# Binarised 3x3 convolution with group norm: splitting the window row copies among the Scalar, Vector and GpSimd engines

A Trainium2 kernel in raw Bass, reviewed for correctness before it was run.

## The reference

~~~python
import numpy as np
import jax
import jax.numpy as jnp
def _softmax(x, axis=-1):
    return jax.nn.softmax(x, axis=axis)
def _gelu(x):
    return jax.nn.gelu(x, approximate=True)
def _silu(x):
    return jax.nn.silu(x)
def _sigmoid(x):
    return jax.nn.sigmoid(x)
def _layernorm(x, axis=-1, eps=1e-5):
    m = jnp.mean(x, axis=axis, keepdims=True)
    v = jnp.var(x, axis=axis, keepdims=True)
    return (x - m) / jnp.sqrt(v + eps)
def _scatter_add(tgt, idx, src, axis=0):
    return tgt.at[idx].add(src)
def _segment_sum(src, seg, n):
    return jax.ops.segment_sum(src, seg, n)
kernel_name = 'mk_conv_preact_d1_conv_nchw32_f22e5e'
def setup_inputs(seed: int = 0):
    np.random.seed(seed)
    _w = jnp.asarray
    def _rec_inputs():
        import jax
        import jax.numpy as jnp
        _gk = jax.random.key(seed)
        x = -9.26e-05 + 0.9999 * jax.random.normal(jax.random.fold_in(_gk, 1), (8, 32, 384, 384), jnp.float32)
        return x
    x = _rec_inputs()
    def _L0_conv_setup():
        import jax, jax.numpy as jnp
        import numpy as np
        from jax import lax
        def ste_sign(t):
            return t + lax.stop_gradient(jnp.sign(t) - t)
        key = jax.random.key(seed)
        kx, kw = jax.random.split(key)
        x = jax.random.normal(kx, (8, 32, 384, 384), dtype=jnp.float32)
        W = jax.random.normal(kw, (32, 32, 3, 3), dtype=jnp.float32)
        return {'x': x, 'W': W}
    _L0_conv_all = _L0_conv_setup()
    _L0_conv_in = {k: v for k, v in _L0_conv_all.items() if k in ('W', )}
    del _L0_conv_all
    return {
        "x": x,
        "L0_conv_W": _L0_conv_in["W"],
    }
def reference(x, L0_conv_W):
    import jax
    import jax.numpy as jnp
    def _L0_conv_ref(x, W):
        import jax, jax.numpy as jnp
        import numpy as np
        from jax import lax
        def ste_sign(t):
            return t + lax.stop_gradient(jnp.sign(t) - t)
        xb = ste_sign(x)
        wb = ste_sign(W)
        out = lax.conv_general_dilated(xb, wb, window_strides=(1, 1), padding=[(1, 1), (1, 1)], dimension_numbers=('NCHW', 'OIHW', 'NCHW'))
        return out
    def _gn(v, G=16, eps=1e-5):
        B_, C_, H_, W_ = v.shape
        g = v.reshape(B_, G, C_ // G, H_, W_)
        m = jnp.mean(g, axis=(2, 3, 4), keepdims=True)
        s = jnp.var(g, axis=(2, 3, 4), keepdims=True)
        return ((g - m) / jnp.sqrt(s + eps)).reshape(v.shape)
    def _ln_c(v, eps=1e-6):
        m = jnp.mean(v, axis=1, keepdims=True)
        s = jnp.var(v, axis=1, keepdims=True)
        return (v - m) / jnp.sqrt(s + eps)
    def _ln_t(v, eps=1e-5):
        m = jnp.mean(v, axis=-1, keepdims=True)
        s = jnp.var(v, axis=-1, keepdims=True)
        return (v - m) / jnp.sqrt(s + eps)
    def _to_tokens(v):
        B_, C_, H_, W_ = v.shape
        return v.reshape(B_, C_, H_ * W_).transpose(0, 2, 1)
    def _from_tokens(t, like):
        B_, C_, H_, W_ = like.shape
        return t.transpose(0, 2, 1).reshape(B_, C_, H_, W_)
    x = x + _L0_conv_ref(_gn(x), L0_conv_W)
    return x
_drawn_inputs = setup_inputs
def setup_inputs(seed=0):
    import zlib
    import numpy as np
    out = dict(_drawn_inputs(seed))
    spreads = {}
    factors = {}
    for name, (base, spread) in spreads.items():
        noise = np.random.default_rng([zlib.crc32(name.encode()), seed]).standard_normal(out[name].shape)
        drawn = base * np.exp(spread * noise) if base else spread * noise
        out[name] = jnp.asarray(drawn.astype(out[name].dtype))
    for name, factor in factors.items():
        out[name] = (out[name] * factor).astype(out[name].dtype)
    return out
~~~

## The kernel before

This version passed the check below.

~~~python
from contextlib import ExitStack
import numpy as np
import concourse.bass as bass
from concourse import mybir
BATCH, CH, H, W = 8, 32, 384, 384
GROUP_CH = 2
TAPS = 3
ROWS = 128 // CH
BLOCKS = 4
CHUNKS = H // (ROWS * BLOCKS)
FREE = BLOCKS * W
TOTAL = BATCH * CHUNKS
UNROLL = 4
GROUPS = CHUNKS // UNROLL
RING = 32
RING_GROUPS = RING // UNROLL
LOAD_LAG = 2
WINDOWS = UNROLL
SETS = 2
BANK = 512
PITCH = W + 4
TILE = 64
MEAN_AT = 2
WINDOW_ROWS = ((0, 1, 2, -1), (4, 1, 2, 3))
OUT_ROWS = ((0, 1), (2, 3))
def build(nc, x, weights, same_group, out):
    F32, BF16, I32 = mybir.dt.float32, mybir.dt.bfloat16, mybir.dt.int32
    ACT, ALU, AX = mybir.ActivationFunctionType, mybir.AluOpType, mybir.AxisListType
    with ExitStack() as stack:
        sbuf = lambda name, shape, dt: stack.enter_context(nc.sbuf_tensor(name, shape, dt))
        sem = lambda name: stack.enter_context(nc.semaphore(name))
        ring = sbuf("ring", [128, RING, FREE], F32)
        win_a = sbuf("win_a", [128, WINDOWS * BLOCKS, PITCH], BF16)
        win_b = sbuf("win_b", [128, WINDOWS * BLOCKS, PITCH], BF16)
        raw_weights = sbuf("raw_weights", [128, 2 * TAPS * TILE], F32)
        sign_weights = sbuf("sign_weights", [128, 2 * TAPS * TILE], BF16)
        group_matrix = sbuf("group_matrix", [128, 128], F32)
        chunk_sums = sbuf("chunk_sums", [128, CHUNKS], F32)
        image_sum = sbuf("image_sum", [128, 1], F32)
        minus_mean = sbuf("minus_mean", [128, 1], F32)
        psum = [stack.enter_context(nc.psum_tensor(f"psum_{s}", [128, BLOCKS, BANK], F32)) for s in range(SETS)]
        loaded = [sem(f"loaded_{d}") for d in range(UNROLL)]
        stored = [sem(f"stored_{d}") for d in range(UNROLL)]
        constants_in = sem("constants_in")
        weights_signed = sem("weights_signed")
        windows_zeroed = sem("windows_zeroed")
        summed = sem("summed")
        image_summed = sem("image_summed")
        group_summed = sem("group_summed")
        mean_taken = sem("mean_taken")
        signed = sem("signed")
        rows_copied = sem("rows_copied")
        windows_ready = sem("windows_ready")
        convolved = sem("convolved")
        added = sem("added")
        block = stack.enter_context(nc.Block())
        @block.sync
        def _(sp):
            def load(group, d, slot_group):
                sp.dma_start(ring[:, slot_group * UNROLL + d, :], x[group * UNROLL + d]).then_inc(loaded[d], 16)
            sp.dma_start(raw_weights[:], weights).then_inc(constants_in, 16)
            sp.dma_start(group_matrix[:], same_group).then_inc(constants_in, 16)
            def standing_alone(*waits):
                counts = [(semaphore, sp.to_reg(count)) for semaphore, count in waits]
                sp.wait_ge(constants_in, 32)
                for semaphore, count in counts:
                    sp.wait_ge(semaphore, count)
            def store(group, d):
                sp.dma_start(out[group * UNROLL + d],
                             ring[:, (group % RING_GROUPS) * UNROLL + d, :]).then_inc(stored[d], 16)
            def reload(group, d):
                standing_alone((stored[d], group * 16 + 16), (loaded[d], (group + RING_GROUPS) * 16))
                load(group + RING_GROUPS, d, group % RING_GROUPS)
            for d in range(UNROLL):
                load(0, d, 0)
            with sp.Fori(1, RING_GROUPS) as group:
                for d in range(UNROLL):
                    standing_alone((loaded[d], group * 16))
                    load(group, d, group)
            refills = BATCH * GROUPS - RING_GROUPS
            for d in range(UNROLL):
                sp.wait_ge(added, d + SETS + 1)
                store(0, d)
                if d >= LOAD_LAG:
                    sp.wait_ge(stored[d - LOAD_LAG], 16)
                    sp.wait_ge(loaded[d - LOAD_LAG], RING_GROUPS * 16)
                    load(RING_GROUPS, d - LOAD_LAG, 0)
            with sp.Fori(1, refills) as group:
                for d in range(UNROLL):
                    standing_alone((added, group * UNROLL + (d + SETS + 1)))
                    store(group, d)
                    if d >= LOAD_LAG:
                        reload(group, d - LOAD_LAG)
                    else:
                        reload(group - 1, d - LOAD_LAG + UNROLL)
            for d in range(UNROLL - LOAD_LAG, UNROLL):
                sp.wait_ge(stored[d], refills * 16)
                sp.wait_ge(loaded[d], (BATCH * GROUPS - 1) * 16)
                load(BATCH * GROUPS - 1, d, (refills - 1) % RING_GROUPS)
            with sp.Fori(refills, BATCH * GROUPS) as group:
                for d in range(UNROLL):
                    standing_alone((added, group * UNROLL + (d + SETS + 1)), (stored[d], group * 16))
                    store(group, d)
            for d in range(UNROLL):
                sp.wait_ge(stored[d], BATCH * GROUPS * 16)
        @block.vector
        def _(dve):
            def chunk_sum(group, column_group, d):
                dve.wait_ge(loaded[d], group * 16 + 16)
                nc.vector.tensor_reduce(chunk_sums[:, bass.ds(column_group * UNROLL + d, 1)],
                                        ring[:, (group % RING_GROUPS) * UNROLL + d, :],
                                        AX.X, ALU.add).then_inc(summed, 1)
            def image_total(image):
                dve.wait_ge(summed, (image + 1) * CHUNKS)
                nc.vector.tensor_reduce(image_sum[:], chunk_sums[:], AX.X, ALU.add).then_inc(image_summed, 1)
            def add(group, d):
                n = group * UNROLL + d
                slot = ring[:, (group % RING_GROUPS) * UNROLL + d, :].rearrange("p (k w) -> p k w", k=BLOCKS)
                dve.wait_ge(convolved, n + WINDOWS + 1)
                nc.vector.tensor_tensor(slot, psum[d % SETS][:, :, 0:W], slot, ALU.add).then_inc(added, 1)
            def image(b, sum_next, sum_after):
                with dve.Fori(0, GROUPS - 1) as g:
                    for d in range(UNROLL):
                        add(b * GROUPS + g, d)
                        if sum_next:
                            chunk_sum((b + 1) * GROUPS + g + 1, g + 1, d)
                if sum_next:
                    image_total(b + 1)
                    dve.wait_ge(image_summed, b + 2)
                for d in range(UNROLL):
                    add(b * GROUPS + (GROUPS - 1), d)
                    if sum_after:
                        chunk_sum((b + 2) * GROUPS, 0, d)
            dve.sem_inc(added, SETS)
            with dve.Fori(0, GROUPS) as g:
                for d in range(UNROLL):
                    chunk_sum(g, g, d)
            image_total(0)
            dve.wait_ge(image_summed, 1)
            for d in range(UNROLL):
                chunk_sum(GROUPS, 0, d)
            with dve.Fori(0, BATCH - 2) as b:
                image(b, True, True)
            image(BATCH - 2, True, False)
            image(BATCH - 1, False, False)
        @block.scalar
        def _(act):
            act.wait_ge(constants_in, 32)
            nc.scalar.activation(sign_weights[:], raw_weights[:], ACT.Sign).then_inc(weights_signed, 1)
            act.wait_ge(windows_zeroed, 1)
            with act.Fori(0, BATCH) as b:
                act.wait_ge(signed, b * CHUNKS)
                act.wait_ge(group_summed, b + 1)
                nc.scalar.activation(minus_mean[:], psum[0][:, 0, 0:1], ACT.Copy,
                                     scale=-1.0 / (GROUP_CH * H * W)).then_inc(mean_taken, 1)
                act.wait_ge(mean_taken, b + 1)
                with act.Fori(0, GROUPS) as g:
                    for d in range(UNROLL):
                        n = (b * GROUPS + g) * UNROLL + d
                        act.wait_ge(convolved, n + 1)
                        slot = ring[:, ((b * GROUPS + g) % RING_GROUPS) * UNROLL + d, :]
                        nc.scalar.activation(win_b[:, d * BLOCKS:(d + 1) * BLOCKS, 1:1 + W],
                                             slot.rearrange("p (k w) -> p k w", k=BLOCKS),
                                             ACT.Sign, bias=minus_mean[:]).then_inc(signed, 1)
        @block.gpsimd
        def _(pool):
            SLOTS = WINDOWS * BLOCKS
            a, b_ = win_a[:].bitcast(I32), win_b[:].bitcast(I32)
            r0, r3, most = slice(0, CH), slice(3 * CH, 4 * CH), slice(0, 3 * CH)
            nc.gpsimd.memset(b_, 0)
            nc.gpsimd.memset(a, 0).then_inc(windows_zeroed, 1)
            def standing_alone(*waits):
                counts = [(semaphore, pool.to_reg(count)) for semaphore, count in waits]
                pool.wait_ge(windows_zeroed, 1)
                for semaphore, count in counts:
                    pool.wait_ge(semaphore, count)
            def windows(group, first, last):
                for d in range(UNROLL):
                    n = group * UNROLL + d
                    k, end = d * BLOCKS, (d + 1) * BLOCKS
                    standing_alone((signed, n + 1), (convolved, n + WINDOWS - 2))
                    nc.gpsimd.tensor_copy(a[most, k:end], b_[most, k:end]).then_inc(rows_copied, 1)
                    if d < UNROLL - 1:
                        nc.gpsimd.tensor_copy(a[r3, k + 1:end + 1], b_[r3, k:end])
                    else:
                        nc.gpsimd.tensor_copy(a[r3, k + 1:end], b_[r3, k:end - 1])
                        if last:
                            nc.gpsimd.memset(a[r3, 0:1], 0)
                        else:
                            nc.gpsimd.tensor_copy(a[r3, 0:1], b_[r3, end - 1:end])
                    standing_alone((rows_copied, n + 1))
                    if d > 0:
                        nc.gpsimd.tensor_copy(b_[r0, k - 1:end - 1], a[r0, k:end]).then_inc(windows_ready, 1)
                    else:
                        nc.gpsimd.tensor_copy(b_[r0, k:end - 1], a[r0, k + 1:end])
                        if not first:
                            nc.gpsimd.tensor_copy(b_[r0, SLOTS - 1:SLOTS], a[r0, 0:1]).then_inc(windows_ready, 1)
                if last:
                    nc.gpsimd.memset(b_[r0, SLOTS - 1:SLOTS], 0).then_inc(windows_ready, 1)
            with pool.Fori(0, BATCH) as b:
                windows(b * GROUPS, True, False)
                with pool.Fori(1, GROUPS - 1) as g:
                    windows(b * GROUPS + g, False, False)
                windows(b * GROUPS + (GROUPS - 1), False, True)
        @block.tensor
        def _(pe):
            def group_sum(image):
                pe.wait_ge(image_summed, image + 1)
                nc.tensor.matmul(psum[0][:, 0, 0:1], group_matrix[:], image_sum[:],
                                 start=True, stop=True).then_inc(group_summed, 1)
                pe.wait_ge(mean_taken, image + 1)
            def convolve(group, d):
                n = group * UNROLL + d
                pe.wait_ge(windows_ready, n + 1)
                for k in range(BLOCKS):
                    for dx in range(TAPS):
                        for tile, window in enumerate((win_a, win_b)):
                            at = (tile * TAPS + dx) * TILE
                            done = nc.tensor.matmul(
                                psum[d % SETS][tile * TILE:(tile + 1) * TILE, k, 0:W],
                                sign_weights[:, at:at + TILE], window[:, d * BLOCKS + k, dx:dx + W],
                                start=(dx == 0), stop=(dx == TAPS - 1))
                done.then_inc(convolved, 1)
            def image(b, mean_next):
                with pe.Fori(0, GROUPS - 1) as g:
                    for d in range(UNROLL):
                        pe.wait_ge(added, (b * GROUPS + g) * UNROLL + d + 1)
                        convolve(b * GROUPS + g, d)
                for d in range(UNROLL):
                    last = b * GROUPS + (GROUPS - 1)
                    pe.wait_ge(added, last * UNROLL + d + 1)
                    if mean_next and d == MEAN_AT:
                        group_sum(b + 1)
                    convolve(last, d)
            pe.sem_inc(convolved, WINDOWS)
            pe.wait_ge(constants_in, 32)
            pe.wait_ge(weights_signed, 1)
            group_sum(0)
            with pe.Fori(0, BATCH - 1) as b:
                image(b, True)
            image(BATCH - 1, False)
def kernel(x, L0_conv_W):
    import concourse.bacc as bacc
    from concourse.bass_utils import run_bass_kernel_spmd
    xs = np.asarray(x).reshape(BATCH, CH, CHUNKS, BLOCKS, ROWS, W).transpose(0, 2, 4, 1, 3, 5)
    xs = np.ascontiguousarray(xs).reshape(TOTAL, 128, FREE)
    w = np.asarray(L0_conv_W)
    ws = np.zeros((ROWS, CH, 2, TAPS, 2, CH), w.dtype)
    for tile in range(2):
        for i, row in enumerate(WINDOW_ROWS[tile]):
            for o, out_row in enumerate(OUT_ROWS[tile]):
                dy = row - out_row + TAPS // 2
                if 0 <= dy < TAPS:
                    ws[i, :, tile, :, o, :] = w[:, :, dy, :].transpose(1, 2, 0)
    ws = ws.reshape(128, 2 * TAPS * TILE)
    group = (np.arange(128) % CH) // GROUP_CH
    same = (group[:, None] == group[None, :]).astype(np.float32)
    nc = bacc.Bacc("TRN2", target_bir_lowering=False, num_devices=1, dynamic_dma_scratch_size=1024)
    F32 = mybir.dt.float32
    x_in = nc.dram_tensor("x_chunks", xs.shape, F32, kind="ExternalInput").ap()
    w_in = nc.dram_tensor("weights", ws.shape, F32, kind="ExternalInput").ap()
    g_in = nc.dram_tensor("same_group", same.shape, F32, kind="ExternalInput").ap()
    o_out = nc.dram_tensor("out_chunks", xs.shape, F32, kind="ExternalOutput").ap()
    build(nc, x_in, w_in, g_in, o_out)
    result = run_bass_kernel_spmd(nc, [{"x_chunks": xs, "weights": ws, "same_group": same}], core_ids=[0])
    o = np.asarray(result.results[0]["out_chunks"]).reshape(BATCH, CHUNKS, ROWS, CH, BLOCKS, W)
    return np.ascontiguousarray(o.transpose(0, 3, 1, 4, 2, 5)).reshape(BATCH, CH, H, W)
~~~

## The change

The change takes most of the window building off GpSimd. The Scalar engine copies rows 0 to 2 of each signed chunk from `win_b` to `win_a`, GpSimd keeps only the row above, and the Vector engine writes the row below, running three chunks ahead of its additions. `windows_ready` is split into `row_above_ready` and `row_below_ready`, and the weight signing moves onto `signed`, which shifts the later counts by one. Whole-window copies on Scalar and GpSimd now use fp32 views of the bf16 pairs.

~~~diff
--- before.py
+++ after.py
@@ -15,8 +15,9 @@
 RING = 32
 RING_GROUPS = RING // UNROLL
 LOAD_LAG = 2
 WINDOWS = UNROLL
+LEAD = 3
 SETS = 2
 BANK = 512
 PITCH = W + 4
 TILE = 64
@@ -41,19 +42,22 @@
         psum = [stack.enter_context(nc.psum_tensor(f"psum_{s}", [128, BLOCKS, BANK], F32)) for s in range(SETS)]
         loaded = [sem(f"loaded_{d}") for d in range(UNROLL)]
         stored = [sem(f"stored_{d}") for d in range(UNROLL)]
         constants_in = sem("constants_in")
-        weights_signed = sem("weights_signed")
         windows_zeroed = sem("windows_zeroed")
         summed = sem("summed")
         image_summed = sem("image_summed")
         group_summed = sem("group_summed")
         mean_taken = sem("mean_taken")
         signed = sem("signed")
         rows_copied = sem("rows_copied")
-        windows_ready = sem("windows_ready")
+        row_above_ready = sem("row_above_ready")
+        row_below_ready = sem("row_below_ready")
         convolved = sem("convolved")
         added = sem("added")
+        words_a, words_b = win_a[:].bitcast(F32), win_b[:].bitcast(F32)
+        r0, r3, most = slice(0, CH), slice(3 * CH, 4 * CH), slice(0, 3 * CH)
+        SLOTS = WINDOWS * BLOCKS
         block = stack.enter_context(nc.Block())
         @block.sync
         def _(sp):
             def load(group, d, slot_group):
@@ -117,18 +121,40 @@
                 n = group * UNROLL + d
                 slot = ring[:, (group % RING_GROUPS) * UNROLL + d, :].rearrange("p (k w) -> p k w", k=BLOCKS)
                 dve.wait_ge(convolved, n + WINDOWS + 1)
                 nc.vector.tensor_tensor(slot, psum[d % SETS][:, :, 0:W], slot, ALU.add).then_inc(added, 1)
+            def rows_below(group, d, above=True):
+                n = group * UNROLL + d
+                k, end = d * BLOCKS, (d + 1) * BLOCKS
+                dve.wait_ge(rows_copied, n + 1)
+                if d > 0:
+                    nc.vector.tensor_copy(win_b[r0, k - 1:end - 1], win_a[r0, k:end]).then_inc(row_below_ready, 1)
+                else:
+                    if above:
+                        nc.vector.tensor_copy(win_b[r0, SLOTS - 1:SLOTS], win_a[r0, 0:1]).then_inc(row_below_ready, 1)
+                    nc.vector.tensor_copy(win_b[r0, k:end - 1], win_a[r0, k + 1:end])
+            def below_image():
+                nc.vector.memset(win_b[r0, SLOTS - 1:SLOTS], 0).then_inc(row_below_ready, 1)
             def image(b, sum_next, sum_after):
+                for d in range(LEAD):
+                    rows_below(b * GROUPS, d, above=False)
                 with dve.Fori(0, GROUPS - 1) as g:
                     for d in range(UNROLL):
+                        if d + LEAD < UNROLL:
+                            rows_below(b * GROUPS + g, d + LEAD)
+                        else:
+                            rows_below(b * GROUPS + g + 1, d + LEAD - UNROLL)
                         add(b * GROUPS + g, d)
                         if sum_next:
                             chunk_sum((b + 1) * GROUPS + g + 1, g + 1, d)
                 if sum_next:
                     image_total(b + 1)
                     dve.wait_ge(image_summed, b + 2)
                 for d in range(UNROLL):
+                    if d + LEAD < UNROLL:
+                        rows_below(b * GROUPS + (GROUPS - 1), d + LEAD)
+                    elif d + LEAD == UNROLL:
+                        below_image()
                     add(b * GROUPS + (GROUPS - 1), d)
                     if sum_after:
                         chunk_sum((b + 2) * GROUPS, 0, d)
             dve.sem_inc(added, SETS)
@@ -145,12 +171,12 @@
             image(BATCH - 1, False, False)
         @block.scalar
         def _(act):
             act.wait_ge(constants_in, 32)
-            nc.scalar.activation(sign_weights[:], raw_weights[:], ACT.Sign).then_inc(weights_signed, 1)
+            nc.scalar.activation(sign_weights[:], raw_weights[:], ACT.Sign).then_inc(signed, 1)
             act.wait_ge(windows_zeroed, 1)
             with act.Fori(0, BATCH) as b:
-                act.wait_ge(signed, b * CHUNKS)
+                act.wait_ge(signed, b * CHUNKS + 1)
                 act.wait_ge(group_summed, b + 1)
                 nc.scalar.activation(minus_mean[:], psum[0][:, 0, 0:1], ACT.Copy,
                                      scale=-1.0 / (GROUP_CH * H * W)).then_inc(mean_taken, 1)
                 act.wait_ge(mean_taken, b + 1)
@@ -161,48 +187,37 @@
                         slot = ring[:, ((b * GROUPS + g) % RING_GROUPS) * UNROLL + d, :]
                         nc.scalar.activation(win_b[:, d * BLOCKS:(d + 1) * BLOCKS, 1:1 + W],
                                              slot.rearrange("p (k w) -> p k w", k=BLOCKS),
                                              ACT.Sign, bias=minus_mean[:]).then_inc(signed, 1)
+                        act.wait_ge(signed, n + 2)
+                        nc.scalar.copy(words_a[most, d * BLOCKS:(d + 1) * BLOCKS],
+                                       words_b[most, d * BLOCKS:(d + 1) * BLOCKS]).then_inc(rows_copied, 1)
         @block.gpsimd
         def _(pool):
-            SLOTS = WINDOWS * BLOCKS
-            a, b_ = win_a[:].bitcast(I32), win_b[:].bitcast(I32)
-            r0, r3, most = slice(0, CH), slice(3 * CH, 4 * CH), slice(0, 3 * CH)
-            nc.gpsimd.memset(b_, 0)
-            nc.gpsimd.memset(a, 0).then_inc(windows_zeroed, 1)
+            nc.gpsimd.memset(words_b, 0)
+            nc.gpsimd.memset(words_a, 0).then_inc(windows_zeroed, 1)
             def standing_alone(*waits):
                 counts = [(semaphore, pool.to_reg(count)) for semaphore, count in waits]
                 pool.wait_ge(windows_zeroed, 1)
                 for semaphore, count in counts:
                     pool.wait_ge(semaphore, count)
-            def windows(group, first, last):
+            def rows_above(group, last):
                 for d in range(UNROLL):
                     n = group * UNROLL + d
                     k, end = d * BLOCKS, (d + 1) * BLOCKS
-                    standing_alone((signed, n + 1), (convolved, n + WINDOWS - 2))
-                    nc.gpsimd.tensor_copy(a[most, k:end], b_[most, k:end]).then_inc(rows_copied, 1)
+                    standing_alone((signed, n + 2), (convolved, n + WINDOWS - 2))
                     if d < UNROLL - 1:
-                        nc.gpsimd.tensor_copy(a[r3, k + 1:end + 1], b_[r3, k:end])
+                        nc.gpsimd.tensor_copy(words_a[r3, k + 1:end + 1], words_b[r3, k:end]).then_inc(row_above_ready, 1)
                     else:
-                        nc.gpsimd.tensor_copy(a[r3, k + 1:end], b_[r3, k:end - 1])
                         if last:
-                            nc.gpsimd.memset(a[r3, 0:1], 0)
+                            nc.gpsimd.memset(words_a[r3, 0:1], 0)
                         else:
-                            nc.gpsimd.tensor_copy(a[r3, 0:1], b_[r3, end - 1:end])
-                    standing_alone((rows_copied, n + 1))
-                    if d > 0:
-                        nc.gpsimd.tensor_copy(b_[r0, k - 1:end - 1], a[r0, k:end]).then_inc(windows_ready, 1)
-                    else:
-                        nc.gpsimd.tensor_copy(b_[r0, k:end - 1], a[r0, k + 1:end])
-                        if not first:
-                            nc.gpsimd.tensor_copy(b_[r0, SLOTS - 1:SLOTS], a[r0, 0:1]).then_inc(windows_ready, 1)
-                if last:
-                    nc.gpsimd.memset(b_[r0, SLOTS - 1:SLOTS], 0).then_inc(windows_ready, 1)
+                            nc.gpsimd.tensor_copy(words_a[r3, 0:1], words_b[r3, end - 1:end])
+                        nc.gpsimd.tensor_copy(words_a[r3, k + 1:end], words_b[r3, k:end - 1]).then_inc(row_above_ready, 1)
             with pool.Fori(0, BATCH) as b:
-                windows(b * GROUPS, True, False)
-                with pool.Fori(1, GROUPS - 1) as g:
-                    windows(b * GROUPS + g, False, False)
-                windows(b * GROUPS + (GROUPS - 1), False, True)
+                with pool.Fori(0, GROUPS - 1) as g:
+                    rows_above(b * GROUPS + g, False)
+                rows_above(b * GROUPS + (GROUPS - 1), True)
         @block.tensor
         def _(pe):
             def group_sum(image):
                 pe.wait_ge(image_summed, image + 1)
@@ -210,9 +225,10 @@
                                  start=True, stop=True).then_inc(group_summed, 1)
                 pe.wait_ge(mean_taken, image + 1)
             def convolve(group, d):
                 n = group * UNROLL + d
-                pe.wait_ge(windows_ready, n + 1)
+                pe.wait_ge(row_above_ready, n + 1)
+                pe.wait_ge(row_below_ready, n + 1)
                 for k in range(BLOCKS):
                     for dx in range(TAPS):
                         for tile, window in enumerate((win_a, win_b)):
                             at = (tile * TAPS + dx) * TILE
@@ -233,9 +249,9 @@
                         group_sum(b + 1)
                     convolve(last, d)
             pe.sem_inc(convolved, WINDOWS)
             pe.wait_ge(constants_in, 32)
-            pe.wait_ge(weights_signed, 1)
+            pe.wait_ge(signed, 1)
             group_sum(0)
             with pe.Fori(0, BATCH - 1) as b:
                 image(b, True)
             image(BATCH - 1, False)
~~~

## The check

The check is the build for the chip, then a run in the instruction-level simulator with its race detector on. The run must end, and the outputs must be finite and agree with the reference within bounds. The ways it can end:

A. it passes
B. a data race: two accesses to the same memory (SBUF, PSUM or DRAM) that nothing orders, a PSUM bank conflict among them
C. a semaphore race: a wait that different increments can meet, or an increment or clear that is not ordered with a wait and can change what the wait sees
D. deadlock or hang: instructions wait on each other for ever, whether the build finds the cycle, the simulator stops, or the run times out
E. NaN or inf turns up in an output or on the way
F. wrong values: finite, but they differ from the reference by more than the check allows
G. a read of memory that was never written or still holds another tile's data, or an access out of bounds
H. the build refuses the kernel: no space, an operand or instruction that the hardware rules do not allow, or a check of the builder such as low-precision accumulation
I. the chip stops the program with an error

## The review, before the run

**`win_b`.** Sign of chunk n overwrites its slot after `act.wait_ge(convolved, n + 1)`. With four initial credits, this means convolution n-4 is finished. That convolution had waited for both ready semaphores, so GpSimd's reads of `r3` and Vector's writes of `r0` for that slot are finished too. The Scalar copy follows `act.wait_ge(signed, n + 2)`, where the extra one is the weight signing. Vector replaces `r0` only after `dve.wait_ge(rows_copied, n + 1)`, so copies n-1 and n have already read the original row 0. GpSimd reads only partitions 96–127, which Vector never touches.

**`win_a`.** Scalar writes partitions 0–95 and GpSimd writes 96–127. GpSimd writes one block into the next chunk's slot and waits for `convolved` at `n + WINDOWS - 2`, so convolution n-3, the last user of that slot, is done. Vector's reads of `r0` finish before convolution n, which precedes Scalar's next copy into the slot. Safe.

**`row_below_ready`.** In each image, chunk 0 gives no increment (`above=False`), chunks 1–23 give one each, and `below_image` gives one, for 24 in all. Chunk n becomes ready when chunk n+1 supplies its row.

The place that looks weakest is `d == 0`, where the increment sits on the first copy and the copy to `win_b[r0, k:end - 1]` has none. The increment releases only chunk n-1, which needs just block 15. Chunk n waits for the `d == 1` increment, issued later on the same in-order engine. The earlier version already relied on a later increment covering an earlier GpSimd copy.

**`row_above_ready`.** There is one increment per chunk. At `d == 3` the unsignalled write to `a[r3, 0:1]` comes before the signalled copy. The first image starts from the zeroed window, and later images from the `last` memset.

**Vector order and deadlock.** Before `add(n)`, Vector waits for copy n+3. That needs sign n+3 and hence convolution n-1, which `add(n-1)` already awaited. Convolution n needs only the row below from n+1.

At an image's end, `rows_below` for chunk 23 precedes `add(20)`, and `below_image` precedes `add(21)`. The tensor engine takes the mean before chunk 22, after `add(20)`. Scalar can then compute the mean, for which the tensor engine waits, and afterwards sign the next image while convolutions 22 and 23 run. The next image's first three `rows_below` need only convolutions 20–22. No cycle.

**`signed`.** Only Scalar increments it. Scalar's `b * CHUNKS + 1`, GpSimd's `n + 2` and the tensor engine's `1` all carry the offset.

**PSUM, ring, stores.** These are unchanged. The in-place addition still follows the sign's read, through `signed`, GpSimd, `row_above_ready` and `convolved`. The mean uses `psum[0]` after `add(20)` freed it.

**Shapes and initialisation.** Each row is 388 bf16, or 194 words, and starts on a 4-byte boundary. Both windows are zeroed before any sign. The chain to Vector passes through Scalar's wait for `windows_zeroed`. No Vector instruction has two SBUF tensor inputs.

**Numerics: the place deserving least trust.** `nc.scalar.copy` copies the packed pairs as fp32 words. A pair such as 0x3F80BF80 is an ordinary finite value, and copying it at scale 1 is exact.

Word 192 holds column 384 in its low half and zero padding in its high half, giving 0x00003F80 or 0x0000BF80, both fp32 subnormals. A flush there would lose the last image column for every row copied as words and corrupt outputs at columns 382 and 383. The Trainium skill's "ScalarE activation tables" page reports bitwise agreement with its fp32 evaluation steps on subnormals for the functions tested. It does not name Copy among them. Plain fp32 evaluation in the simulator also keeps them. No pair forms a NaN or infinity, since the high half is only ±1 or 0.

Chances: A 81%, B 6%, C 2%, D 2%, E 1%, F 5%, G 1%, H 1%, I 1%.

Forecast: A

## The result

The version passed the check.

## Which parts matter

Each of these was run through the same check:

- the change without its part at lines 121 to 131 (from `def image(b, sum_next, sum_after):`) of the kernel before: deadlocked ("DeadlockException: Deadlock detected! / simulate(): machine quiescent with 42 timeline(s) still parked — deadlock: /   core 0 I-1098: parked on SemWait { wait: SyncWait { sync_type: semaphore, id: 118, ant_name: Some("convolved"), wait_mode: sem_ge_reg, wait_value: None, wait_reg: Some("Pool_tmp_1093") }, receive_overhead_ns: 35 }")

## Why

The version passed, so under the simulator and its race detector the orders below held. One run with a part left out bears on one of them. The broken variants named here are not run unless stated otherwise.

**Supply of the row below.** `row_below_ready` is raised only by Vector. With 24 chunks per image, `above=False` suppresses the increment for chunk 0, chunks 1 to 23 give one each, and `below_image` gives the 24th. That matches `pe.wait_ge(row_below_ready, n + 1)` across images. Without the suppression there would be one increment too many per image, and a convolution could start before its row arrived. Without `below_image` the last chunk of the first image would wait for ever.

The run without the new code in `image` shows what these calls carry. With no call to `rows_below` or `below_image`, nothing raises `row_below_ready`.

In the tensor engine's order, `convolve` for chunk 0 first waits on `row_above_ready`. It then waits on `row_below_ready`, and only afterwards issues `done.then_inc(convolved, 1)`. In GpSimd's order, each chunk waits for `convolved` at `n + WINDOWS - 2` before its copies. `convolved` starts with four credits, so chunks 0, 1 and 2 pass at 2, 3 and 4, and chunk 3 needs 5. GpSimd therefore waits for the tensor engine, which waits for an increment that no engine issues. The tool text names the `convolved` wait with a Pool register; that this is chunk 3 comes from the count, not from the text.

**Vector's own order.** `rows_below` for chunk n+3 stands before `add(n)`. It needs copy n+3, and so convolution n-1, which the preceding `add` already awaited. Convolution n needs the row from chunk n+1, which is already written. If Vector copied the row from chunk n+1 only after `add(n)`, that addition would wait for a convolution whose row Vector had still to write.

**Reuse of `win_b`.** Scalar copies row 0 to `win_a` before Vector replaces it, because of `dve.wait_ge(rows_copied, n + 1)`. The next sign into the slot waits for the convolution four chunks back. The increment at `d == 0` releases only the preceding chunk. The unsignalled copy into `win_b[r0, k:end - 1]` comes before the signalled copy at `d == 1`, whose increment releases the `d == 0` chunk.

**Shifted counts.** The weight signing is the first increment of `signed`, and only Scalar raises that semaphore. GpSimd's `n + 2` and `act.wait_ge(signed, n + 2)` account for it. An `n + 1` left in either place would allow a read of `win_b` before that chunk's sign had finished.

**Word copies.** Word 192 holds column 384 and a zero, an fp32 subnormal whenever the sign is nonzero. Flushing it would remove the last image column from rows copied this way and disturb outputs at columns 382 and 383. Agreement within bounds fits with the simulator keeping these bits. The bounds are not printed and no run isolates this copy, so the pass does not prove bitwise preservation.

The evidence also does not show which waits have slack; only one part was removed.

## On a chip

The pass leaves open whether a chip keeps the subnormal words through `nc.scalar.copy` and through GpSimd's fp32 copies; the Trainium skill's "ScalarE activation tables" page reports bitwise agreement on subnormals only for the functions tested and does not name Copy among them. The pass also leaves open whether the signal of a later Vector copy covers the unsignalled one before it in every timing, which nothing shown settles for exactly this pattern.

## The review in hindsight

The forecast was right. The deciding step was the count "chunk 0 gives no increment (`above=False`), chunks 1–23 give one each, and `below_image` gives one, for 24 in all", together with placing each Vector row copy ahead of the additions that depend on it. The run without the calls in `image` confirms that this supply is essential.

The numeric paragraph found the unusual case, a lone bf16 in the low half of a word, and worked out its bit patterns. It examined only `nc.scalar.copy`. GpSimd's copies changed from an integer view to an fp32 view as well, so the row above carries the same subnormal words and deserved the same question. That omission did not affect the forecast.

## What to carry to other kernels

When one ready count is split between engines, total each new semaphore's increments over a whole image, including the first and last chunk, and find which wait starves if that engine's calls are absent. When an increment is added at the head of a shared semaphore, check every wait on it for the offset. When packed narrow data is copied through a wider float view, write out the words at the edges, since they can be subnormal even where all other words are ordinary.
